# A change to a kernel

A Trainium2 kernel in raw Bass. Each change is traced through the code before it is run; then its result is given, and at the end why.

## The inputs

From the reference program:

~~~python
kernel_name = 'mk_conv_preact_d2_conv_nchw256_8f5d54'
~~~

The reference program's inputs, by name, type and shape:

~~~text
x: float32 [8, 256, 56, 56]
L0_conv_w1: float32 [128, 256]
L0_conv_b1: float32 [128]
L0_conv_w2: float32 [3136, 128]
L0_conv_b2: float32 [3136]
L1_conv_weight: float32 [256, 256, 3, 3]
L1_conv_bias: float32 [256]
L1_conv_ln_weight: float32 [256]
L1_conv_ln_bias: float32 [256]
~~~

## The kernel

This version passes the check below. Parts that the changes do not touch are left out, as marked.

~~~python
from contextlib import ExitStack
import numpy as np
import concourse.bass as bass
from concourse import mybir
B, C, HW = 8, 256, 56
PIX = HW * HW
RC = 128
K, PAD = 7, 3
TAPS = K * K
PW = HW + 2 * PAD
PN = PW * PW
ROWS = 8
NK = HW // ROWS
PX = ROWS * HW
PCH = ROWS * PW
STEPS = 2 * NK
VROWS = PW - 3
HLEN = PN - 3
G = C // 4
# ... lines 20 to 22 left out
CW = HW + 2
CN = CW * CW
KK = 9
TILES = 2 * NK
QUADS = ([("H", r, 0) for r in (0, 1, 2)] + [("V", 0, c) for c in (4, 5, 6)]
         + [("H", r, 3) for r in (4, 5, 6)] + [("V", 3, c) for c in (0, 1, 2)])
CENTRE = 12
DQ = [0, 1, 3, 4, 6, 7, 9, 10]
PQ = [2, 5, 8, 11]
# ... lines 32 to 37 stand in the diff
    kind, r, c = QUADS[q]
    return [(r * K + c + s) if kind == "H" else ((r + s) * K + c) for s in range(4)]
def build(nc, x, w1, b1, w2, b2, cw, cbias, lnw, lnb, ident_d, sel_d, mask_d, out):
# ... lines 41 to 44 left out
    AX = mybir.AxisListType.X
    xs = x.rearrange("b (h g s) r w -> b h s g (r w)", h=2, s=4)
    outs = out.rearrange("b (h g s) r w -> b h s g (r w)", h=2, s=4)
    xn_d = nc.dram_tensor("xn_padded", (B, C, PN), f32).ap()
    xns = xn_d.rearrange("b (h g s) n -> b h s g n", h=2, s=4)
    t_d = nc.dram_tensor("t_all", (B, RC, PIX), f32).ap()
    x1_d = nc.dram_tensor("x1_all", (B, 2, 128, PIX), f32).ap()
    wq_d = nc.dram_tensor("wq_all", (128, 4 * KK * 128), bf16).ap()
    nc.disable_value_cache = True
    ctx = ExitStack()
    with ctx:
        def sb(name, shape, dt=f32):
            return ctx.enter_context(nc.sbuf_tensor(name, shape, dt))
        def ps(name, shape):
            return ctx.enter_context(nc.psum_tensor(name, shape, f32))
        def sem(name):
            return ctx.enter_context(nc.semaphore(name))
        def counts(value):
            return not isinstance(value, int) or value > 0
        def view(ap, dims):
            return bass.AP(ap.tensor, ap.offset, [list(ap.ap[0])] + dims)
        shift_rows = sb("shift_rows", [128, 4, VROWS * PW])
        shift_cols = sb("shift_cols", [128, 4, HLEN])
        prod = sb("prod", [128, DRING + PRING, 4 * PX])
        w2T = sb("w2T", [128, 2, 13, 128])
        w1T = sb("w1T", [128, 2, 128])
        wt_sb = sb("wt_sb", [128, 2, PX])
        t_in = sb("t_in", [128, 2, PX])
        xres = sb("xres", [128, 2, PX])
        xc = sb("xc", [128, 2, PCH])
        raw = sb("raw", [128, 2, 2, PX])
        xn = sb("xn", [128, 2, PCH])
        t_out = sb("t_out", [128, PX])
        mask = sb("mask", [128, 128])
        ones = sb("ones", [128, 128])
        sel = sb("sel", [128, 32])
# ... lines 81 to 87 stand in the diff
        mn1 = sb("mn1", [128, B * STEPS])
        H = shift_cols[:, :, :].rearrange("p a b -> p (a b)")
        V = shift_rows[:, :, :].rearrange("p a b -> p (a b)")
        P = prod[:, :, :].rearrange("p a b -> p (a b)")
        w2_raw = H[0:G, 0:TAPS * 128]
        b2_row = H[0:1, 6272:6272 + TAPS * G]
        w1_raw = H[:, 9408:9408 + C]
        w1_ordered = H[:, 9664:9664 + C]
# ... lines 96 to 101 stand in the diff
        wq_ordered = P[:, 0:2304].bitcast(bf16)
        wqT_stage = wneg
        wt_ps = ps("wt_ps", [128, DRING, 512])
        sb_ps = ps("sb_ps", [128, 512])
# ... lines 106 to 114 stand in the diff
        setup_sb = sem("setup_sb")
        abs_sum = sem("abs_sum")
        abs_ps = sem("abs_ps")
# ... lines 118 to 121 left out
        chain0 = sem("chain0")
        chain1 = sem("chain1")
        raw_in = [sem(f"raw_in{p}") for p in range(2)]
        stat_done = sem("stat_done")
        coef_in = sem("coef_in")
# ... lines 127 to 129 left out
        coef_done = sem("coef_done")
        norm_done = sem("norm_done")
        t_ps = sem("t_ps")
        t_ready = sem("t_ready")
        xn_stored = sem("xn_stored")
        t_stored = sem("t_stored")
# ... lines 136 to 140 left out
        s_made = sem("s_made")
        d_biased = sem("d_biased")
        s_biased = sem("s_biased")
# ... lines 144 to 149 stand in the diff
        x1_stats = sem("x1_stats")
        x1_stored = sem("x1_stored")
        gsum_in = sem("gsum_in")
# ... lines 153 to 166 left out
        def linker(eng, s, base):
            n = [0]
            def link(ins):
                n[0] += 1
                ins.then_inc(s, 1)
                eng.wait_ge(s, base + n[0])
            return link
        def shifted(q, k):
            kind, r, c = QUADS[q]
            buf, pitch = (shift_cols, HLEN) if kind == "H" else (shift_rows, VROWS * PW)
            a = buf[:, 0, (ROWS * k + r) * PW + c:(ROWS * k + r) * PW + c + 1]
            return view(a, [[pitch, 4], [PW, ROWS], [1, HW]])
        def broadcast(wt):
            return view(wt, [[0, 4], [HW, ROWS], [1, HW]])
        def product(n):
            return view(prod[:, n % DRING, 0:1], [[PX, 4], [HW, ROWS], [1, HW]])
        def pool_product(n):
# ... lines 184 to 189 stand in the diff
            return V[:, par * 2 * PIX:(par + 1) * 2 * PIX].rearrange("p (h n) -> p h n", h=2)
        XQ = CN
        def xq(par):
            return H[:, par * XQ:(par + 1) * XQ].bitcast(bf16).rearrange("p (h n) -> p h n", h=2)
        HALF = PIX // 2
        def qtmp(q):
            return H[:, 2 * XQ + (q % 2) * HALF:2 * XQ + (q % 2 + 1) * HALF]
        wqT = H[:, 2 * XQ + 2 * HALF:2 * XQ + 2 * HALF + 2 * KK * 128].bitcast(bf16)
        ident2 = xc[:, 0, 0:128]
        def ybuf(slot):
            return prod[:, slot, 0:PX]
        def conv_bank(t):
            return wt_ps[:, t, 0:PX]
        block = ctx.enter_context(nc.Block())
# ... lines 204 to 218 stand in the diff
            def store_norm(b, k):
                sp.wait_ge(norm_done, b * NK + k + 1)
                o = (ROWS * k + PAD) * PW
                for h in range(2):
# ... lines 223 to 230 stand in the diff
                src = xn_d[b, h * 128:(h + 1) * 128, :]
                for s in range(4):
                    p = slice(32 * s, 32 * s + 32)
                    for dst, n, d in ((shift_rows, nv, s * PW), (shift_cols, nh, s)):
                        sp.dma_start(dst[p, :, o:o + n], src[:, o + d:o + d + n].rearrange("(g q) n -> g q n", q=4)
# ... lines 236 to 244 stand in the diff
                h, k = divmod(i, NK)
                sp.dma_start(xres[:, i % 2, :], xs[b, h, :, :, k * PX:(k + 1) * PX]).then_inc(xres_in[i % 2], 16)
            def store_x1(b, i):
                h, k = divmod(i, NK)
                s = b * STEPS + i
                sp.wait_ge(x1_ready, s + 1)
                sp.dma_start(x1_d[b, h, :, k * PX:(k + 1) * PX], xres[:, i % 2, :]).then_inc(x1_stored, 16)
            def image(b, first, last):
                for i in range(STEPS):
                    s = b * STEPS + i
                    if not last:
                        load_raw(b + 1, i)
                    if counts(s * ND):
                        sp.wait_ge(d_mult, s * ND)
                    if counts(s * NS):
                        sp.wait_ge(s_used, s * NS)
                    if not (last and i == STEPS - 1):
                        load_step(*((b, i + 1) if i + 1 < STEPS else (b + 1, 0)))
                    if i == 0 and not first:
                        load_shifted(b, 0, NK - 1)
                    elif 1 <= i <= NK:
                        load_shifted(b, 1, i - 1)
                    elif i > NK and not last:
                        load_shifted(b + 1, 0, i - NK - 1)
                    if not (first and i == 0):
                        store_x1(*((b, i - 1) if i else (b - 1, STEPS - 1)))
                    if not (last and i == STEPS - 1):
                        if counts(s):
                            sp.wait_ge(x1_stats, s)
                        if counts(s * 16):
                            sp.wait_ge(x1_stored, s * 16)
# ... lines 276 to 305 stand in the diff
            image(B - 1, False, True)
            store_x1(B - 1, STEPS - 1)
            def load_x1(b, par):
                for h in range(2):
                    sp.dma_start(x1b(par)[:, h, :], x1_d[b, h, :, :]).then_inc(x1_in[par], 16)
            sp.wait_ge(d_mult, B * STEPS * ND)
            sp.wait_ge(s_used, B * STEPS * NS)
            sp.wait_ge(x1_stored, B * STEPS * 16)
# ... lines 314 to 318 left out
            def stores(b, par, more):
                for n in range(TILES):
# ... lines 321 to 323 left out
                    sp.dma_start(outs[b, m, :, :, k * PX:(k + 1) * PX], ybuf(slot)).then_inc(y_stored[slot], 16)
# ... lines 325 to 332 left out
                stores(B - 2 + par, par, False)
            for slot in range(4):
                sp.wait_ge(y_stored[slot], B * TILES // 4 * 16)
# ... lines 336 to 359 stand in the diff
            def newton(link, var, root, inv, tmp, last):
                link(v.reciprocal(inv, root))
                link(v.tensor_tensor(tmp, inv, inv, ALU.mult))
                link(v.tensor_tensor(tmp, tmp, var, ALU.mult))
# ... lines 364 to 370 stand in the diff
                newton(link, cf[:, 8:10], cf[:, 10:12], cf[:, 12:14], cf[:, 16:18], link)
                link(v.tensor_tensor(cf[:, 18:20], cf[:, 4:6], cf[:, 12:14], ALU.mult))
                link(v.tensor_scalar_mul(cf[:, 14:16], cf[:, 18:20], -1.0))
# ... lines 374 to 380 stand in the diff
                dve.wait_ge(x1_ready, s + 1)
                at = s if isinstance(s, int) else None
                one = slice(at, at + 1) if at is not None else bass.ds(s, 1)
                v.tensor_reduce(mx1[:, one], xres[:, i % 2, :], AX, ALU.max)
                v.tensor_reduce(mn1[:, one], xres[:, i % 2, :], AX, ALU.min)
                v.bn_stats(st1[:, one, :].rearrange("p a b -> p (a b)"), xres[:, i % 2, :]).then_inc(x1_stats, 1)
            def image(b, first, last):
                for i in range(STEPS):
                    k = i % NK
                    s = b * STEPS + i
                    phase = b * 2 + i // NK
                    for n in range(ND):
                        if n == 0:
# ... lines 394 to 420 stand in the diff
                                          view(w1_raw[:, h * 128:h * 128 + 1], [[1, 4], [4, 32]]))
            last_copy.then_inc(ones_set, 1)
            where = {t: [(q, s) for q in range(13) for s, u in enumerate(quad_taps(q)) if u == t] for t in range(TAPS)}
            for r in range(K):
# ... lines 425 to 428 left out
                        last_copy = v.tensor_copy(w2T[:, :, q, 32 * s:32 * s + 32], src)
                last_copy.then_inc(setup_sb, 1)
            dve.wait_ge(setup_ps, 8)
# ... lines 432 to 442 stand in the diff
            wl = linker(dve, chain1, 0)
            wl(v.tensor_scalar(cf[:, 25:26], sb_ps[:, 64:65], 1.0 / (C * C * KK), 0.7, ALU.mult, ALU.mult))
            wl(v.tensor_scalar_mul(cf[:, 26:27], cf[:, 25:26], -1.0))
            wl(v.tensor_scalar(wq, cw_raw, cf[:, 25:26], None, ALU.is_gt))
            wl(v.tensor_scalar(wneg, cw_raw, cf[:, 26:27], None, ALU.is_lt))
            for mk in range(4):
                o = mk * KK * 128
                src = [view(a[:, o:o + 1], [[KK, 4], [4 * KK, 32], [1, KK]]) for a in (wq, wneg)]
                ins = v.tensor_tensor(view(wq_ordered[:, o:o + 1], [[32, 4], [1, 32], [128, KK]]), src[0], src[1], ALU.subtract)
            ins.then_inc(wq_ready, 1)
            dve.wait_ge(wq_stored, 16)
            image(0, True, False)
            with dve.Fori(1, B - 1) as b:
# ... lines 456 to 461 stand in the diff
            g2 = raw[:, 0, 0, 64:64 + 2 * NI]
            w = [raw[:, 0, 1, NI * n:NI * (n + 1)] for n in range(24)]
            gm, gv, root, rg, tmp, dd, e1, e2, aa, bb, mxr, mnr = w[:12]
            us, uu = w[12], w[13]
            cand = raw[:, 1, 0, 0:2 * NI]
            small = raw[:, 1, 1, :]
            dve.wait_ge(x1_stats, B * STEPS)
            dve.wait_ge(norm_done, B * NK)
            for n in range(NI):
                link(v.bn_aggr(ag[:, n, :], st1[:, n * NK:(n + 1) * NK, :]))
            link(v.tensor_reduce(mxr, mx1[:, :].rearrange("p (n k) -> p n k", k=NK), AX, ALU.max))
            link(v.tensor_reduce(mnr, mn1[:, :].rearrange("p (n k) -> p n k", k=NK), AX, ALU.min))
            link(v.tensor_copy(g2[:, 0:NI], ag[:, :, 0]))
            link(v.tensor_tensor(tmp, g2[:, 0:NI], g2[:, 0:NI], ALU.mult))
            link(v.tensor_tensor(g2[:, NI:2 * NI], tmp, ag[:, :, 1], ALU.add))
            v.nop().then_inc(gsum_in, 1)
            dve.wait_ge(gsum_ps, 1)
            link(v.tensor_copy(gm, misc_ps[:, 0:NI]))
            link(v.tensor_tensor(tmp, gm, gm, ALU.mult))
            link(v.tensor_tensor(gv, misc_ps[:, NI:2 * NI], tmp, ALU.subtract))
# ... lines 482 to 486 left out
            link(v.tensor_tensor(e1, dd, rg, ALU.mult))
            link(v.tensor_tensor(e2, dd, dd, ALU.mult))
            link(v.tensor_tensor(e2, e2, ag[:, :, 1], ALU.add))
            link(v.tensor_tensor(e2, e2, rg, ALU.mult))
            link(v.tensor_tensor(e2, e2, rg, ALU.mult))
            link(v.tensor_tensor(us[:, 0:B], e1[:, 0:NI:2], e1[:, 1:NI:2], ALU.add))
            link(v.tensor_tensor(us[:, B:2 * B], e2[:, 0:NI:2], e2[:, 1:NI:2], ALU.add))
            v.nop().then_inc(gsum_in, 1)
            dve.wait_ge(gsum_ps, 2)
            link(v.tensor_scalar_mul(uu, misc_ps[:, 64:64 + 2 * B], 1.0 / C))
            mu, v2 = uu[:, 0:B], uu[:, B:2 * B]
            link(v.tensor_tensor(tmp[:, 0:B], mu, mu, ALU.mult))
# ... lines 499 to 539 left out
            def quantise(b, q, par):
# ... lines 541 to 543 left out
                if q == 0:
                    if counts((b - 1) * TILES):
                        dve.wait_ge(conv_done, (b - 1) * TILES)
                lq(v.tensor_scalar(qtmp(q), qtmp(q), MAGIC, MAGIC, ALU.add, ALU.subtract))
                inner = xq(par)[:, h, :].rearrange("p (r c) -> p r c", c=CW)[:, 1 + 28 * half:29 + 28 * half, 1:1 + HW]
                lq(v.tensor_scalar(inner, qtmp(q).rearrange("p (r c) -> p r c", c=HW), Q_B, -Q_B, ALU.min, ALU.max))
                v.nop().then_inc(q_ready, 1)
            def outputs(b, par, more):
                for n in range(TILES):
# ... lines 553 to 555 left out
                    v.tensor_tensor(ybuf(slot), ybuf(slot), x1b(par)[:, m, k * PX:(k + 1) * PX], ALU.add).then_inc(y_ready, 1)
# ... lines 557 to 568 left out
        def _(pool):
            g = nc.gpsimd
            def image(b, first, last):
                for i in range(STEPS):
                    k = i % NK
                    s = b * STEPS + i
# ... lines 575 to 579 left out
                    rows = lambda a: a.rearrange("p (r c) -> p r c", c=HW)
                    centre = xc[:, par, :].rearrange("p (r c) -> p r c", c=PW)[:, :, PAD:PAD + HW]
                    g.tensor_tensor(rows(wt), rows(wt), centre, ALU.mult).then_inc(centre_mult, 1)
                    pool.wait_ge(centre_mult, s + 1)
                    pool.wait_ge(xres_in[par], (b * NK + i // 2 + 1) * 16)
                    g.tensor_tensor(xres[:, par, :], xres[:, par, :], wt, ALU.add).then_inc(s_used, 1)
                    for kk in (k, k + 1)[:2 if k + 1 < NK else 1]:
                        pool.wait_ge(shift_in[kk], (phase + 1) * 128)
                    for n in range(NP):
                        pool.wait_ge(s_biased, s * NS + n + 2)
                        if counts(s * NP + n + 1 - PRING):
# ... lines 591 to 596 stand in the diff
                image(b, False, False)
            image(B - 1, False, True)
        @block.scalar
        def _(act):
            a = nc.scalar
# ... lines 602 to 612 stand in the diff
                                       bias=cf[:, 14 + h:15 + h], scale=cf[:, 12 + h:13 + h])
# ... lines 614 to 622 stand in the diff
            def image(b, first, last):
                for i in range(STEPS):
                    h = i // NK
                    s = b * STEPS + i
                    for kind, n in ORDER:
                        q = quad_of(kind, n)
                        bias = b2c[:, h * 13 + q:h * 13 + q + 1]
                        if kind == "D":
                            act.wait_ge(d_made, s * ND + n + 1)
                            w = wt_ps[:, n % DRING, 0:PX]
                            a.activation(w, w, ACT.Identity, bias=bias).then_inc(d_biased, 1)
                        else:
                            act.wait_ge(s_made, s * NS + n + 1)
                            if counts(s * NS + n - 1):
                                act.wait_ge(s_used, s * NS + n - 1)
# ... lines 638 to 658 stand in the diff
                a.activation(wqT_stage[:, r * 1024:r * 1024 + n], wt_ps[:, r % 4, :].bitcast(bf16)[:, 0:n], ACT.Copy).then_inc(wq_sb, 1)
            act.wait_ge(wq_sb, 5)
# ... lines 661 to 666 left out
            w = [raw[:, 0, 1, NI * n:NI * (n + 1)] for n in range(24)]
            small = raw[:, 1, 1, :]
# ... lines 669 to 672 left out
            aa, bb, ys = raw[:, 0, 1, 8 * NI:9 * NI], raw[:, 0, 1, 9 * NI:10 * NI], small[:, 21:22]
            def affine_of(b, pairs, q, par):
                h, half = divmod(q, 2)
                act.wait_ge(x1_in[par], (pairs + 1) * 32)
                if counts(b * 4 + q - 1):
                    act.wait_ge(q_ready, b * 4 + q - 1)
                c = b * 2 + h
                one = slice(c, c + 1) if isinstance(c, int) else bass.ds(c, 1)
                src = x1b(par)[:, h, half * HALF:(half + 1) * HALF]
                a.activation(qtmp(q), src, ACT.Identity, bias=shown[:, 1, h:h + 1], scale=shown[:, 0, h:h + 1]).then_inc(act_q, 1)
            shown = raw[:, 1, 0, 64:68].rearrange("p (t h) -> p t h", t=2)
            def show(b, pairs):
                c = b * 2
                two = slice(c, c + 2) if isinstance(c, int) else bass.ds(c, 2)
                if counts(b * 4):
                    act.wait_ge(act_q, b * 4)
                a.activation(shown[:, 0, :], aa[:, two], ACT.Copy)
                a.activation(shown[:, 1, :], bb[:, two], ACT.Copy).then_inc(shown_ready, 1)
                act.wait_ge(shown_ready, b + 1)
            def outputs(b, pairs, par, more):
                for n in range(TILES):
# ... lines 694 to 697 left out
                    if counts((pairs * (2 * TILES // 4) + tile // 4) * 16):
                        act.wait_ge(y_stored[slot], (pairs * (2 * TILES // 4) + tile // 4) * 16)
                    a.activation(ybuf(slot), conv_bank(slot), ACT.Identity, bias=bias_c[:, m:m + 1], scale=ys).then_inc(y_scaled, 1)
# ... lines 701 to 715 left out
        @block.tensor
        def _(pe):
# ... lines 718 to 725 stand in the diff
                if counts(b * NK + k):
                    pe.wait_ge(t_ready, b * NK + k)
                for h in range(2):
                    inner = xn[:, h, :].rearrange("p (r c) -> p r c", c=PW)[:, :, PAD:PAD + HW]
                    ins = mm(misc_ps[:, 0:PX], w1T[:, h, :], inner, start=h == 0, stop=h == 1)
                ins.then_inc(t_ps, 1)
            def make(b, i, kind, n):
                s = b * STEPS + i
                if (kind, n) == ("D", 0):
                    pe.wait_ge(tin_in[i % 2], (b * NK + i // 2 + 1) * 16)
                lhsT = w2T[:, i // NK, quad_of(kind, n), :]
                if kind == "D":
                    if counts(s * ND + n + 1 - DRING):
                        pe.wait_ge(d_mult, s * ND + n + 1 - DRING)
                    mm(wt_ps[:, n % DRING, 0:PX], lhsT, t_in[:, i % 2, :], start=True, stop=True).then_inc(d_made, 1)
                else:
                    if counts(s * NS + n):
                        pe.wait_ge(s_biased, s * NS + n)
                    mm(sb_ps[:, 0:PX], lhsT, t_in[:, i % 2, :], start=True, stop=True).then_inc(s_made, 1)
# ... lines 745 to 751 stand in the diff
                    buf, done = DRING + n % PRING, p_added
                if start:
                    if counts(s - 1):
                        pe.wait_ge(x1_ready, s - 1)
                for j in range(4):
# ... lines 757 to 785 stand in the diff
                    pe.wait_ge(setup_sb, r - 3)
                for c in range(K):
                    t = r * K + c
                    ins = nc.tensor.transpose(wt_ps[:, r % 4, c * G:(c + 1) * G], w2_raw[:, t * 128:(t + 1) * 128], ident[0:G, 0:G])
                ins.then_inc(setup_ps, 1)
            pe.wait_ge(ones_set, 1)
            for h in range(2):
                for q in range(13):
                    taps = quad_taps(q)
                    for j in range(4):
                        o = h * 32 * TAPS + taps[j]
                        ins = mm(sb_ps[32 * j:32 * j + 32, h * 13 + q:h * 13 + q + 1], view(b2_row[:, o:o + 1], [[TAPS, 32]]),
                                 ones[0:1, 0:1], start=True, stop=True)
            ins.then_inc(setup_ps, 1)
            pe.wait_ge(ones_set, 3)
# ... lines 801 to 810 stand in the diff
            pe.wait_ge(ones_set, 2)
            for r in range(5):
                if counts(r - 3):
                    pe.wait_ge(wq_sb, r - 3)
                for n in range(8 if r < 4 else 4):
                    o = (r * 8 + n) * 128
                    src = wq_ordered[:, o:o + 128]
# ... lines 818 to 824 stand in the diff
                image(b, False, False)
            image(B - 1, False, True)
            NI = 2 * B
            small = raw[:, 1, 1, :]
            pe.wait_ge(gsum_in, 1)
            mm(misc_ps[:, 0:2 * NI], mask[:, :], raw[:, 0, 0, 64:64 + 2 * NI], start=True, stop=True).then_inc(gsum_ps, 1)
            pe.wait_ge(gsum_in, 3)
            mm(misc_ps[:, 64:64 + 2 * B], ones[:, :], raw[:, 0, 1, 12 * NI:13 * NI], start=True, stop=True).then_inc(gsum_ps, 1)
            pe.wait_ge(gsum_in, 5)
            pe.wait_ge(ident_in, 16)
            mm(misc_ps[0:1, 128:256], small[:, 16:17], ident2, start=True, stop=True).then_inc(gsum_ps, 1)
            pe.wait_ge(gsum_in, 6)
            mm(misc_ps[:, 256:257], ones[0:1, :], small[0:1, 18:19], start=True, stop=True).then_inc(gsum_ps, 1)
            def conv(b, par):
                pe.wait_ge(q_ready, (b + 1) * 4)
                for n in range(TILES):
                    k, m = divmod(n, 2)
                    slot = (TILES * par + n) % 4
                    if counts(b * TILES + n - 3):
                        pe.wait_ge(y_scaled, b * TILES + n - 3)
                    c = 0
                    for kh in range(2):
                        src = xq(par)[:, kh, :].rearrange("p (r c) -> p r c", c=CW)
                        for tap in range(KK):
                            dy, dx = divmod(tap, 3)
                            o = ((m * 2 + kh) * KK + tap) * 128
                            ins = mm(conv_bank(slot), wqT[:, o:o + 128], src[:, ROWS * k + dy:ROWS * k + dy + ROWS, dx:dx + HW],
                                     start=c == 0, stop=c == 2 * KK - 1)
                            c += 1
                    ins.then_inc(conv_done, 1)
# ... lines 855 to 883 left out
~~~

## The check

Each version is built for the chip and then run in the instruction-level simulator with its race detector on. The run must end, and the outputs must be finite and agree with the reference within bounds. A version can fail by a data race, a semaphore race, a deadlock, NaN or inf, wrong values, a read of memory that it has not written, or a refusal by the build. The simulator fills memory that was never written with NaN and refuses most reads of bytes that still belong to an earlier tile.

## Change 1, to the kernel above

~~~diff
--- before.py
+++ after.py
@@ -32,6 +32,9 @@
 ND, NP = len(DQ), len(PQ)
 NS = NP + 1
 DRING, PRING = 4, 2
+PAIR = (5, 6)
+ADDED = [n for n in range(ND) if n not in PAIR]
+NA = len(ADDED) + 1
 def quad_taps(q):
     if q == CENTRE:
         return [PAD * K + PAD] * 4
@@ -81,7 +84,7 @@
         b2c = sb("b2c", [128, 26])
         cols = sb("cols", [128, 8])
         b1c, lnw_c, lnb_c, bias_c = cols[:, 0:1], cols[:, 1:3], cols[:, 3:5], cols[:, 5:7]
-        st0 = sb("st0", [128, 2, NK, 6])
+        sums = sb("sums", [128, 4, NK])
         cf = sb("cf", [128, 32])
         st1 = sb("st1", [128, B * STEPS, 6])
         mx1 = sb("mx1", [128, B * STEPS])
@@ -96,6 +99,10 @@
         ident = P[:, 9216:9344]
         ident_b = P[:, 9344:9408].bitcast(bf16)
         zeros = V[:, 0:16 * PAD * PW]
+        x_first = V[:, 3000:3000 + 2 * PIX].rearrange("p (h n) -> p h n", h=2)
+        square_out = V[:, 9300:9300 + PIX]
+        xn_first = [H[:, 9920 + n * 2 * PCH:9920 + (n + 1) * 2 * PCH].rearrange("p (h n) -> p h n", h=2) for n in range(4)]
+        t_first = [H[:, 13888 + n * PX:13888 + (n + 1) * PX] for n in range(3)]
         cw_raw = P[:, 0:2 * C * KK]
         wq = P[:, 4608:6912].bitcast(bf16)
         wneg = P[:, 6912:9216].bitcast(bf16)
@@ -106,9 +113,16 @@
         acc_ps = ps("acc_ps", [128, 2, 512])
         misc_ps = ps("misc_ps", [128, 512])
         const_in = sem("const_in")
+        vec_in = sem("vec_in")
         w2_in = sem("w2_in")
+        x_first_in = sem("x_first_in")
+        squares_done = sem("squares_done")
+        xn_first_stored = [sem(f"xn_first_stored{n}") for n in range(4)]
+        t_first_stored = [sem(f"t_first_stored{n}") for n in range(3)]
         cw_in = sem("cw_in")
         zero_set = sem("zero_set")
+        sums_zero = sem("sums_zero")
+        squares_one = sem("squares_one")
         zero_stored = sem("zero_stored")
         ones_set = sem("ones_set")
         setup_ps = sem("setup_ps")
@@ -144,6 +158,7 @@
         d_mult = sem("d_mult")
         centre_mult = sem("centre_mult")
         s_used = sem("s_used")
+        pair_sum = sem("pair_sum")
         d_added = sem("d_added")
         p_added = sem("p_added")
         x1_ready = sem("x1_ready")
@@ -184,6 +199,9 @@
             return view(prod[:, DRING + n % PRING, 0:1], [[PX, 4], [HW, ROWS], [1, HW]])
         ORDER = [("D", 0), ("D", 1), ("S", 0), ("D", 2), ("S", 1), ("D", 3), ("S", 2), ("D", 4), ("D", 5), ("S", 3),
                  ("D", 6), ("D", 7), ("S", 4)]
+        AHEAD = 6
+        def first_bank(k):
+            return misc_ps[:, 0:PX] if k % 2 == 0 else acc_ps[:, 1, 0:PX]
         def quad_of(kind, n):
             return DQ[n] if kind == "D" else (PQ[n - 1] if n else CENTRE)
         def x1b(par):
@@ -204,15 +222,10 @@
         @block.sync
         def _(sp):
             def load_raw(b, j):
-                if j >= 2 and j - 2 < NK:
-                    if counts(b * NK + (j - 2) + 1):
-                        sp.wait_ge(stat_done, b * NK + (j - 2) + 1)
-                elif j >= 2:
-                    if counts(b * NK + (j - 2 - NK) + 1):
-                        sp.wait_ge(norm_done, b * NK + (j - 2 - NK) + 1)
+                if 2 <= j < NK + 2:
+                    sp.wait_ge(stat_done, (b - 1) * NK + (j - 2) + 1)
                 else:
-                    if counts(b * NK - 1 + j):
-                        sp.wait_ge(norm_done, b * NK - 1 + j)
+                    sp.wait_ge(norm_done, b * NK + (j - 2 - NK if j >= 2 else j - 2) + 1)
                 k = j % NK
                 for h in range(2):
                     sp.dma_start(raw[:, j % 2, h, :], xs[b, h, :, :, k * PX:(k + 1) * PX]).then_inc(raw_in[j % 2], 16)
@@ -223,8 +236,25 @@
                     sp.dma_start(xns[b, h, :, :, o:o + PCH], xn[:, h, :]).then_inc(xn_stored, 16)
                 sp.wait_ge(t_ready, b * NK + k + 1)
                 sp.dma_start(t_d[b, :, k * PX:(k + 1) * PX], t_out[:, :]).then_inc(t_stored, 16)
-            def load_shifted(b, h, k, first=False):
-                sp.wait_ge(xn_stored, (b * NK + k + 1) * 32)
+            def store_first(k):
+                sp.wait_ge(norm_done, k + 1)
+                o = (ROWS * k + PAD) * PW
+                for h in range(2):
+                    sp.dma_start(xns[0, h, :, :, o:o + PCH], xn_first[k % 4][:, h, :]).then_inc(xn_first_stored[k % 4], 16)
+                sp.wait_ge(t_ready, k + 1)
+                sp.dma_start(t_d[0, :, k * PX:(k + 1) * PX], t_first[k % 3]).then_inc(t_first_stored[k % 3], 16)
+            def wait_norm_stored(b, k):
+                if isinstance(b, int) and b == 0:
+                    sp.wait_ge(xn_first_stored[k % 4], (k // 4 + 1) * 32)
+                else:
+                    sp.wait_ge(xn_stored, ((b - 1) * NK + k + 1) * 32)
+            def wait_t_stored(b, k):
+                if isinstance(b, int) and b == 0:
+                    sp.wait_ge(t_first_stored[k % 3], (k // 3 + 1) * 16)
+                else:
+                    sp.wait_ge(t_stored, ((b - 1) * NK + k + 1) * 16)
+            def load_shifted(b, h, k):
+                wait_norm_stored(b, k)
                 o = k * PCH
                 nv = PCH if k < NK - 1 else VROWS * PW - o
                 nh = PCH if k < NK - 1 else HLEN - o
@@ -236,9 +266,9 @@
                                      ).then_inc(shift_in[k], 16)
             def load_step(b, i):
                 h, k = divmod(i, NK)
-                sp.wait_ge(t_stored, (b * NK + k + 1) * 16)
+                wait_t_stored(b, k)
                 sp.dma_start(t_in[:, i % 2, :], t_d[b, :, k * PX:(k + 1) * PX]).then_inc(tin_in[i % 2], 16)
-                sp.wait_ge(xn_stored, (b * NK + k + 1) * 32)
+                wait_norm_stored(b, k)
                 o = (ROWS * k + PAD) * PW
                 sp.dma_start(xc[:, i % 2, :], xns[b, h, :, :, o:o + PCH]).then_inc(xc_in[i % 2], 16)
             def load_xres(b, i):
@@ -276,30 +306,33 @@
                         load_xres(*((b, i + 1) if i + 1 < STEPS else (b + 1, 0)))
                     if i >= NK and not last:
                         store_norm(b + 1, i - NK)
+            for h in range(2):
+                sp.dma_start(x_first[:, h, :], xs[0, h, :, :, :]).then_inc(x_first_in, 16)
             for dst, src in ((sel[:, :], sel_d), (mask[:, :], mask_d), (ident, ident_d), (w1_raw, w1),
                              (b1c, b1.rearrange("(p o) -> p o", o=1))):
                 sp.dma_start(dst, src).then_inc(const_in, 16)
+            sp.dma_start(w2_raw.rearrange("g (p r) -> g p r", r=128), w2.rearrange("(g p) r -> g p r", p=TAPS)).then_inc(w2_in, 16)
+            sp.dma_start(b2_row, b2.rearrange("(a n) -> a n", a=1)).then_inc(w2_in, 16)
             for dst, src in ((lnw_c, lnw), (lnb_c, lnb), (bias_c, cbias)):
                 v = src.rearrange("(h g s o) -> h s g o", h=2, s=4, o=1)
                 for h in range(2):
-                    sp.dma_start(dst[:, h:h + 1], v[h], allow_slow_non_contiguous=True).then_inc(const_in, 16)
-            sp.dma_start(w2_raw.rearrange("g (p r) -> g p r", r=128), w2.rearrange("(g p) r -> g p r", p=TAPS)).then_inc(w2_in, 16)
-            sp.dma_start(b2_row, b2.rearrange("(a n) -> a n", a=1)).then_inc(w2_in, 16)
+                    sp.dma_start(dst[:, h:h + 1], v[h], allow_slow_non_contiguous=True).then_inc(vec_in, 16)
             sp.wait_ge(zero_set, 1)
             allrows = xn_d.rearrange("b c n -> (b c) n").rearrange("(p q) n -> p q n", q=16)
             for o in (0, PN - PAD * PW):
                 sp.dma_start(allrows[:, :, o:o + PAD * PW], zeros.rearrange("p (q n) -> p q n", q=16)).then_inc(zero_stored, 16)
-            for j in range(STEPS):
-                load_raw(0, j)
-                if j > NK:
-                    store_norm(0, j - NK - 1)
-            store_norm(0, NK - 1)
+            cws = cw.rearrange("(m g s) i a b -> m s g (i a b)", m=2, s=4)
+            for m in range(2):
+                sp.dma_start(cw_raw[:, m * C * KK:(m + 1) * C * KK], cws[m]).then_inc(cw_in, 16)
+            for k in range(NK):
+                store_first(k)
             sp.wait_ge(zero_stored, 32)
             sp.wait_ge(setup_sb, 9)
             for k in range(NK):
                 load_shifted(0, 0, k)
-            load_step(0, 0)
-            load_xres(0, 0)
+                if k == 1:
+                    load_step(0, 0)
+                    load_xres(0, 0)
             image(0, True, False)
             with sp.Fori(1, B - 1) as b:
                 image(b, False, False)
@@ -336,24 +369,14 @@
         @block.vector
         def _(dve):
             v = nc.vector
-            NL0 = 13
-            def stats(b, k):
-                dve.wait_ge(raw_in[k % 2], (b * NK + k // 2 + 1) * 32)
-                v.bn_stats(st0[:, 0, k, :], raw[:, k % 2, 0, :])
-                v.bn_stats(st0[:, 1, k, :], raw[:, k % 2, 1, :]).then_inc(stat_done, 1)
+            NL0 = 10
             def coef_a(b):
+                dve.wait_ge(stat_done, b * NK)
+                v.tensor_reduce(cf[:, 0:4], sums[:, :, :], AX, ALU.add).then_inc(coef_in, 1)
+            def coef_b(b):
                 link = linker(dve, chain0, b * NL0)
-                dve.wait_ge(stat_done, (b + 1) * NK)
-                v.memset(cf[:, 31:32], 0.0)
-                v.bn_aggr(cf[:, 20:22], st0[:, 0, :, :])
-                link(v.bn_aggr(cf[:, 22:24], st0[:, 1, :, :]))
-                link(v.tensor_copy(cf[:, 0:2], cf[:, 20:24:2]))
-                link(v.tensor_tensor(cf[:, 16:18], cf[:, 0:2], cf[:, 0:2], ALU.mult))
-                v.tensor_tensor(cf[:, 2:4], cf[:, 16:18], cf[:, 21:24:2], ALU.add).then_inc(coef_in, 1)
-            def coef_b(b):
-                link = linker(dve, chain0, b * NL0 + 3)
                 dve.wait_ge(coef_ps, b + 1)
-                link(v.tensor_copy(cf[:, 4:8], misc_ps[:, 0:4]))
+                link(v.tensor_scalar_mul(cf[:, 4:8], misc_ps[:, 0:4], 1.0 / PIX))
                 link(v.tensor_tensor(cf[:, 16:18], cf[:, 4:6], cf[:, 4:6], ALU.mult))
                 link(v.tensor_tensor(cf[:, 18:20], cf[:, 6:8], cf[:, 16:18], ALU.subtract))
                 v.tensor_scalar_add(cf[:, 8:10], cf[:, 18:20], GN_EPS).then_inc(var_ready, 1)
@@ -364,7 +387,7 @@
                 link(v.tensor_scalar(tmp, tmp, -0.5, 1.5, ALU.mult, ALU.add))
                 last(v.tensor_tensor(inv, inv, tmp, ALU.mult))
             def coef_c(b):
-                link = linker(dve, chain0, b * NL0 + 6)
+                link = linker(dve, chain0, b * NL0 + 3)
                 dve.wait_ge(std_ready, b + 1)
                 if counts(b * NK):
                     dve.wait_ge(norm_done, b * NK)
@@ -374,7 +397,7 @@
                 v.nop().then_inc(coef_done, 1)
             def finish(b, i):
                 s = b * STEPS + i
-                dve.wait_ge(d_added, (s + 1) * ND)
+                dve.wait_ge(d_added, (s + 1) * NA)
                 dve.wait_ge(p_added, (s + 1) * NP)
                 dve.wait_ge(s_used, s * NS + 1)
                 v.tensor_tensor(xres[:, i % 2, :], acc_ps[:, i % 2, 0:PX], xres[:, i % 2, :], ALU.add).then_inc(x1_ready, 1)
@@ -394,27 +417,37 @@
                             for kk in (k, k + 1)[:2 if k + 1 < NK else 1]:
                                 dve.wait_ge(shift_in[kk], (phase + 1) * 128)
                         dve.wait_ge(d_biased, s * ND + n + 1)
-                        if counts(s * ND + n + 1 - DRING):
-                            dve.wait_ge(d_added, s * ND + n + 1 - DRING)
+                        if n < DRING and n % DRING != PAIR[0] % DRING:
+                            before = (s - 1) * NA + (ADDED + [PAIR[1]]).index(n + DRING) + 1
+                            if counts(before):
+                                dve.wait_ge(d_added, before)
+                        elif n >= DRING:
+                            dve.wait_ge(d_added, s * NA + n - DRING + 1)
                         v.tensor_tensor(product(n), broadcast(wt_ps[:, n % DRING, 0:PX]), shifted(DQ[n], k), ALU.mult
                                         ).then_inc(d_mult, 1)
+                        if n == 1 and i == NK and not last:
+                            coef_c(b + 1)
                         if n == 1 and not (first and i == 0):
                             finish(*((b, i - 1) if i else (b - 1, STEPS - 1)))
-                        if last:
-                            continue
-                        if n == 0 and i == NK:
-                            coef_b(b + 1)
-                        if n == 3 and i == NK:
-                            coef_c(b + 1)
-                        if n == 5 and i < NK:
-                            stats(b + 1, i)
-                        if n == 5 and i == NK - 1:
+                        if n == 4 and i == NK - 1 and not last:
                             coef_a(b + 1)
-            v.memset(zeros, 0.0).then_inc(zero_set, 1)
-            v.memset(ones[:, :], 1.0)
-            v.memset(xn[:, :, :], 0.0).then_inc(ones_set, 1)
-            if counts(11 * 16):
-                dve.wait_ge(const_in, 11 * 16)
+                    dve.wait_ge(d_mult, s * ND + PAIR[1] + 1)
+                    two = [prod[:, n % DRING, :] for n in PAIR]
+                    v.tensor_tensor(two[1], two[0], two[1], ALU.add).then_inc(pair_sum, 1)
+                    if i == NK - 1 and not last:
+                        coef_b(b + 1)
+            v.memset(sums[:, :, :], 0.0).then_inc(sums_zero, 1)
+            dve.wait_ge(sums_zero, 1)
+            dve.wait_ge(x_first_in, 32)
+            for h in range(2):
+                ins = v.tensor_reduce(sums[:, h, 0:1], x_first[:, h, :], AX, ALU.add)
+            ins.then_inc(squares_done, 1)
+            dve.wait_ge(squares_done, 2)
+            v.tensor_reduce(cf[:, 0:4], sums[:, :, :], AX, ALU.add).then_inc(coef_in, 1)
+            coef_b(0)
+            coef_c(0)
+            dve.wait_ge(const_in, 80)
+            dve.wait_ge(ones_set, 1)
             v.tensor_copy(ident_b, ident).then_inc(ones_set, 1)
             for h in range(2):
                 last_copy = v.tensor_copy(view(w1_ordered[:, h * 128:h * 128 + 1], [[32, 4], [1, 32]]),
@@ -432,11 +465,6 @@
             v.tensor_copy(b2c[:, :], sb_ps[:, 0:26]).then_inc(setup_sb, 1)
             dve.wait_ge(setup_ps, 9)
             v.tensor_copy(w1T[:, :, :].rearrange("p a b -> p (a b)"), acc_ps[:, 0, 0:256]).then_inc(setup_sb, 1)
-            for k in range(NK):
-                stats(0, k)
-            coef_a(0)
-            coef_b(0)
-            coef_c(0)
             dve.wait_ge(cw_in, 32)
             v.tensor_reduce(cf[:, 24:25], cw_raw, AX, ALU.add, apply_absolute_value=True).then_inc(abs_sum, 1)
             dve.wait_ge(abs_ps, 1)
@@ -456,6 +484,7 @@
                 image(b, False, False)
             image(B - 1, False, True)
             finish(B - 1, STEPS - 1)
+            dve.wait_ge(vec_in, 96)
             link = linker(dve, chain1, 4)
             NI = 2 * B
             ag = raw[:, 0, 0, 0:2 * NI].rearrange("p (n t) -> p n t", t=2)
@@ -591,6 +620,11 @@
                             pool.wait_ge(p_added, s * NP + n + 1 - PRING)
                         g.tensor_tensor(pool_product(n), broadcast(wt_sb[:, (i + n + 1) % 2, :]), shifted(PQ[n], k), ALU.mult
                                         ).then_inc(s_used, 1)
+            g.memset(zeros, 0.0).then_inc(zero_set, 1)
+            for n in range(4):
+                g.memset(xn_first[n], 0.0)
+            g.memset(ones[:, :], 1.0)
+            g.memset(xn[:, :, :], 0.0).then_inc(ones_set, 1)
             pool.wait_ge(wq_stored, 16)
             image(0, True, False)
             with pool.Fori(1, B - 1) as b:
@@ -602,11 +636,10 @@
             def normalise(b, k):
                 j = NK + k
                 act.wait_ge(coef_done, b + 1)
-                act.wait_ge(raw_in[j % 2], (b * NK + j // 2 + 1) * 32)
-                if counts((b * NK + k) * 32):
-                    act.wait_ge(xn_stored, (b * NK + k) * 32)
-                if counts(b * NK + k):
-                    act.wait_ge(t_ps, b * NK + k)
+                act.wait_ge(raw_in[j % 2], ((b - 1) * NK + j // 2 + 1) * 32)
+                if counts((b - 1) * NK + k):
+                    act.wait_ge(xn_stored, ((b - 1) * NK + k) * 32)
+                act.wait_ge(t_ps, b * NK + k)
                 for h in range(2):
                     inner = xn[:, h, :].rearrange("p (r c) -> p r c", c=PW)[:, :, PAD:PAD + HW]
                     ins = a.activation(inner, raw[:, j % 2, h, :].rearrange("p (r c) -> p r c", c=HW), ACT.Identity,
@@ -614,9 +647,35 @@
                 ins.then_inc(norm_done, 1)
             def bias_t(b, k):
                 act.wait_ge(t_ps, b * NK + k + 1)
-                if counts((b * NK + k) * 16):
-                    act.wait_ge(t_stored, (b * NK + k) * 16)
+                if counts((b - 1) * NK + k):
+                    act.wait_ge(t_stored, ((b - 1) * NK + k) * 16)
                 a.activation(t_out[:, :], misc_ps[:, 0:PX], ACT.Identity, bias=b1c).then_inc(t_ready, 1)
+            def stats(b, k):
+                act.wait_ge(raw_in[k % 2], ((b - 1) * NK + k // 2 + 1) * 32)
+                if k == 0:
+                    if counts((b - 1) * NK):
+                        act.wait_ge(t_stored, (b - 1) * NK * 16)
+                if counts((b - 1) * NK + k):
+                    act.wait_ge(stat_done, (b - 1) * NK + k)
+                for h in range(2):
+                    r = raw[:, k % 2, h, :]
+                    a.activation(t_out[:, :] if h == 0 else misc_ps[:, 0:PX], r, ACT.Identity, accum_out=sums[:, h, k:k + 1])
+                    ins = a.activation(r, r, ACT.Square, accum_out=sums[:, 2 + h, k:k + 1])
+                ins.then_inc(stat_done, 1)
+            def normalise_first(k):
+                if k >= 4:
+                    act.wait_ge(xn_first_stored[k % 4], 32)
+                    act.wait_ge(t_ps, k - 3)
+                for h in range(2):
+                    inner = xn_first[k % 4][:, h, :].rearrange("p (r c) -> p r c", c=PW)[:, :, PAD:PAD + HW]
+                    ins = a.activation(inner, x_first[:, h, k * PX:(k + 1) * PX].rearrange("p (r c) -> p r c", c=HW),
+                                       ACT.Identity, bias=cf[:, 14 + h:15 + h], scale=cf[:, 12 + h:13 + h])
+                ins.then_inc(norm_done, 1)
+            def bias_first(k):
+                act.wait_ge(t_ps, k + 1)
+                if k >= 3:
+                    act.wait_ge(t_first_stored[k % 3], k // 3 * 16)
+                a.activation(t_first[k % 3], first_bank(k), ACT.Identity, bias=b1c).then_inc(t_ready, 1)
             def root(b):
                 act.wait_ge(var_ready, b + 1)
                 a.activation(cf[:, 10:12], cf[:, 8:10], ACT.Sqrt).then_inc(std_ready, 1)
@@ -638,21 +697,30 @@
                             a.activation(wt_sb[:, (i + n) % 2, :], sb_ps[:, 0:PX], ACT.Identity, bias=bias).then_inc(s_biased, 1)
                         if last:
                             continue
-                        if (kind, n) == ("D", 3) and i == NK:
+                        if (kind, n) == ("D", 2) and i == NK:
                             root(b + 1)
-                        if (kind, n) == ("D", 5) and i >= NK:
+                        if (kind, n) == ("D", 3) and i < NK:
+                            stats(b + 1, i)
+                        if (kind, n) == ("D", 4) and i >= NK:
                             normalise(b + 1, i - NK)
-                    if not last and i >= NK:
-                        bias_t(b + 1, i - NK)
-            cws = cw.rearrange("(m g s) i a b -> m s g (i a b)", m=2, s=4)
-            for m in range(2):
-                act.dma_start(cw_raw[:, m * C * KK:(m + 1) * C * KK], cws[m]).then_inc(cw_in, 16)
+                        if (kind, n) == ("D", 6) and i >= NK:
+                            bias_t(b + 1, i - NK)
+            act.wait_ge(sums_zero, 1)
+            act.wait_ge(x_first_in, 32)
+            for h in range(2):
+                if h == 1:
+                    act.wait_ge(squares_one, 1)
+                ins = a.activation(square_out, x_first[:, h, :], ACT.Square, accum_out=sums[:, 2 + h, 0:1])
+                ins.then_inc(squares_done if h else squares_one, 1)
             root(0)
             act.wait_ge(ones_set, 1)
-            act.wait_ge(setup_sb, 9)
+            act.wait_ge(const_in, 80)
+            act.wait_ge(coef_done, 1)
+            normalise_first(0)
             for k in range(NK):
-                normalise(0, k)
-                bias_t(0, k)
+                if k + 1 < NK:
+                    normalise_first(k + 1)
+                bias_first(k)
             for r in range(5):
                 n = 1024 if r < 4 else 512
                 act.wait_ge(wq_ps, r + 1)
@@ -718,8 +786,6 @@
             mm = nc.tensor.matmul
             def group_mean(b):
                 pe.wait_ge(coef_in, b + 1)
-                if counts(b * NK):
-                    pe.wait_ge(t_ready, b * NK)
                 mm(misc_ps[:, 0:4], mask[:, :], cf[:, 0:4], start=True, stop=True).then_inc(coef_ps, 1)
             def make_t(b, k):
                 pe.wait_ge(norm_done, b * NK + k + 1)
@@ -745,7 +811,10 @@
             def add(b, i, kind, n, start, stop):
                 s = b * STEPS + i
                 if kind == "D":
-                    pe.wait_ge(d_mult, s * ND + n + 1)
+                    if n == PAIR[1]:
+                        pe.wait_ge(pair_sum, s + 1)
+                    else:
+                        pe.wait_ge(d_mult, s * ND + n + 1)
                     buf, done = n % DRING, d_added
                 else:
                     pe.wait_ge(s_used, s * NS + n + 2)
@@ -757,29 +826,32 @@
                     ins = mm(acc_ps[32 * j:32 * j + 32, i % 2, 0:PX], sel[:, :], prod[:, buf, j * PX:(j + 1) * PX],
                              start=start, stop=stop)
                 ins.then_inc(done, 1)
-            SEQ = [("w", 0, "D", 3), ("a", "D", 0), ("w", 0, "S", 2), ("w", 0, "D", 4), ("a", "D", 1), ("w", 0, "D", 5),
-                   ("a", "D", 2), ("a", "P", 0), ("w", 0, "S", 3), ("w", 0, "D", 6), ("a", "D", 3), ("w", 0, "D", 7),
-                   ("a", "D", 4), ("a", "P", 1), ("w", 0, "S", 4), ("w", 1, "D", 0), ("a", "D", 5), ("t",),
-                   ("w", 1, "D", 1), ("a", "D", 6), ("a", "P", 2), ("w", 1, "S", 0), ("w", 1, "D", 2),
-                   ("a", "D", 7), ("a", "P", 3), ("w", 1, "S", 1)]
+            SEQ = [("w", 0, "S", 2), ("w", 0, "D", 4), ("w", 0, "D", 5), ("a", "D", 0), ("a", "D", 1),
+                   ("w", 0, "S", 3), ("w", 0, "D", 6), ("t",), ("a", "P", 0), ("a", "D", 2),
+                   ("w", 0, "D", 7), ("w", 0, "S", 4), ("a", "P", 1), ("a", "D", 3),
+                   ("w", 1, "D", 0), ("g",), ("w", 1, "D", 1), ("a", "D", 4), ("a", "P", 2),
+                   ("w", 1, "S", 0), ("w", 1, "D", 2), ("a", "D", 7),
+                   ("w", 1, "S", 1), ("w", 1, "D", 3), ("a", "P", 3), ("a", "D", 6)]
             def image(b, first, last):
                 for i in range(STEPS):
-                    if i == NK and not last:
-                        group_mean(b + 1)
                     for e in SEQ:
+                        if e[0] == "g":
+                            if i == NK - 1 and not last:
+                                group_mean(b + 1)
+                            continue
                         if e[0] == "t":
                             if i >= NK and not last:
                                 make_t(b + 1, i - NK)
                         elif e[0] == "a":
-                            add(b, i, e[1], e[2], e[1:] == ("D", 0), e[1:] == ("P", 3))
+                            add(b, i, e[1], e[2], e[1:] == ("D", 0), e[1:] == ("D", 6))
                         elif e[1] == 0:
                             make(b, i, e[2], e[3])
                         elif i + 1 < STEPS:
                             make(b, i + 1, e[2], e[3])
                         elif not last:
                             make(b + 1, 0, e[2], e[3])
-            if counts(11 * 16):
-                pe.wait_ge(const_in, 11 * 16)
+            pe.wait_ge(const_in, 80)
+            group_mean(0)
             pe.wait_ge(w2_in, 32)
             for r in range(K):
                 if counts(r - 3):
@@ -801,10 +873,15 @@
             for h in range(2):
                 ins = nc.tensor.transpose(acc_ps[:, 0, h * 128:(h + 1) * 128], w1_ordered[:, h * 128:(h + 1) * 128], ident[:, :])
             ins.then_inc(setup_ps, 1)
-            group_mean(0)
             pe.wait_ge(setup_sb, 9)
             for k in range(NK):
-                make_t(0, k)
+                pe.wait_ge(norm_done, k + 1)
+                if k >= 2:
+                    pe.wait_ge(t_ready, k - 1)
+                for h in range(2):
+                    inner = xn_first[k % 4][:, h, :].rearrange("p (r c) -> p r c", c=PW)[:, :, PAD:PAD + HW]
+                    ins = mm(first_bank(k), w1T[:, h, :], inner, start=h == 0, stop=h == 1)
+                ins.then_inc(t_ps, 1)
             pe.wait_ge(abs_sum, 1)
             mm(sb_ps[:, 64:65], ones[:, :], cf[:, 24:25], start=True, stop=True).then_inc(abs_ps, 1)
             pe.wait_ge(wq_ready, 1)
@@ -818,7 +895,7 @@
                     ins = nc.tensor.transpose(wt_ps[:, r % 4, :].bitcast(bf16)[:, n * 128:(n + 1) * 128], src, ident_b)
                 ins.then_inc(wq_ps, 1)
             pe.wait_ge(wq_sb, 5)
-            for kind, n in ORDER[:5]:
+            for kind, n in ORDER[:AHEAD]:
                 make(0, 0, kind, n)
             image(0, True, False)
             with pe.Fori(1, B - 1) as b:
~~~

### Trace

1. Hunks in order.
- Constants: PAIR=(5,6), ADDED=[0,1,2,3,4,7], NA=7.
- `st0` becomes `sums`. New aliases: x_first and square_out in V; xn_first (4 slots) and t_first (3 slots) in H.
- New semaphores: vec_in, x_first_in, the two `*_first_stored` lists, squares_*, sums_zero, pair_sum.
- SP: load_raw waits, store_first, stored-waits, head order, cw load.
- DVE: statistics leave, coef_* move, head sums, pair sum, d_added counts. Pool: memsets.
- ACT: stats, normalise_first, bias_first. PE: SEQ, group_mean, pair wait, head banks.

2. Alias ranges. V holds 4*59*62=14632: zeros 0–2976, x_first 3000–9272, square_out 9300–12436, disjoint. H holds 4*3841=15364: w2_raw to 6272, b2_row to 9408, w1 to 9920, xn_first 9920–13888 (992 each), t_first 13888–15232. All fit. `sums` is 28 floats where `st0` was 84, so space shrinks.

3. Head statistics. `dve.wait_ge(squares_done, 2)` needs one increment from ACT and one from DVE, which closes the four sums columns. Columns 1..6 are zeroed, and ACT waits `sums_zero`. `1.0 / PIX` turns the masked sums into means. chain0: coef_b has 3 links, coef_c has 5+2; 10 = NL0.

4. Head deadlock? SP's `zero_set` comes from Pool's first memset. PE waits `const_in` 80 (five DMAs) and coef_in, then issues group_mean(0); DVE coef_b follows, ACT root(0), then coef_c. DVE setup comes after and PE feeds it. ACT normalise_first(4) waits xn_first_stored[0] at 32, issued after norm_done 1, and t_ps 1. bias_first(3) waits t_first_stored[0] at 16. No cycle. vec_in reaches 6*16=96.

5. Head PSUM. Even k uses misc_ps, odd k uses acc_ps bank 1. At k=2 PE waits t_ready 1; at k=3, t_ready 2. misc_ps[0:4] was read by coef_b before coef_done, and norm_done 1 lies behind that. Image 0 step 1 reuses acc bank 1 after `wq_sb` 5, whose increments stand behind bias_first on ACT. Ordered.

6. Pair sum and ring. Add order per step is D0,D1,P0,D2,P1,D3,D4,P2,D7,P3,D6, so d_added positions are D0..D4=1..5, D7=6, D6=7. Next-step D0 waits (s-1)*7+5 (D4), D2 waits 7 (D6), D3 waits 6 (D7), all matching. D4..D7 wait s*7+1..4. D1 reuses slot 1, last read by the pair sum on DVE itself, an in-order queue with D0 between. The pair sum waits d_mult s*8+7, so D5 and D6 have landed. PE add D6 reads slot 2 after pair_sum. Start is D0 and stop is D6; finish waits (s+1)*7. The counts hold.

7. SEQ. The ahead part is D0,D1,S0,D2,S1,D3, equal to ORDER[:6]; the rest S2,D4,D5,S3,D6,D7,S4 follows ORDER. Next-step D3 waits d_mult (s+1)*8, i.e. D7's product, needing d_added 4, already added. `("g",)` at i=6 waits coef_in, which DVE gives after D4 once ACT's stats at D3 finish. coef_c at i=7 waits root, at D2 on ACT, made the step before. No cycle.

8. Image statistics. raw_in counts (b-1)*7+k//2+1 match loads starting at image 1. load_raw j=8 waits stat_done for k=6; j=9 waits norm_done for k=0; next image's j=0 waits norm_done b*7-1. Reuse of t_out waits t_stored, and `stat_done` separates stats rounds. misc_ps: group_mean waits coef_in, behind every stats write. Closed.

9. Padding: Pool zeroes xn_first and xn before `ones_set`; ACT waits it before normalise_first. Closed.

10. SP at the head's end. After store_first(0..6) come `zero_stored`, `setup_sb` and load_shifted(0,0,k), which writes shift_cols, the memory that H aliases. For k=0, n=496 and group 3 starts at 3*3841=11523, so H 11523–12019 is written on every partition block. That covers xn_first[1] (10912–11904) from 11523 and xn_first[2] (11904–12896) up to 12019. Are their last readers finished?

11. ACT and PE: SP passed `t_ready` 7, behind all norm and matmul work. The stores are another matter. xn_first[1] is read by k=1 and k=5; xn_first[2] by k=2 and k=6. load_shifted(0,0,0) waits only `xn_first_stored[0]` at (0//4+1)*32=32, which is k=0's store. ACT's waits before slots 1 and 2 are rewritten are also 32, covering k=1 and k=2. Nothing reached by then waits xn_first_stored[1] or [2] at 64; those waits come at k=5 and k=6.

12. Does the SP queue order them? The Trainium skill's DMA page says completion is not FIFO per issuing engine: only within one ring does a later completion imply earlier reads have finished, and nothing orders the 16 engines. The store's DRAM side `xns[0, h]` has slowest dim s=4 against 128 partitions, giving 4 engines; the shift load has 32 against 32, giving 16. They do not share the same split, so ring order cannot close it.

13. Timing at k=6: its xn stores issue at norm_done 7. SP then waits for one matmul pair and one activation (t_ready 7), issues the t store and goes straight to the shift load. The skill puts a DMA's fixed cost near 2 µs, so the stores can still be in flight. k=1 likewise writes 12019–12515 of xn_first[2]. At k=4, 13507–14003 crosses t_first[0] (13888–14336), whose k=6 store needs t_first_stored[0]=48; load_step(0,0) asked only 16.

14. Does DRAM order hide it? Padded rows read at k=0 are 0..10, produced by the pads and store 0, both waited; that concerns xn_d, not the SBUF source of stores 5 and 6.

15. Forecast. Semaphore counts, ring, banks and values hold on the printed lines. The one open place is SP's shift_cols write over xn_first and t_first slots whose last stores have no completion wait: a data race, met as image 0's shifted loads begin. The remaining doubt is whether the detector credits same-queue DMAs with order.

Verdict before the run: it fails with a data race (chance of passing: 30 in 100).

### Result

The version failed with a data race.

~~~text
RaceCondition: Single-core race (core 0)
WRITE(shift_cols) without proper synchronization with prior op READ(shift_cols) that updates xn_first_stored1 to 64, but this WRITE only waited on xn_first_stored1 >= 32. Both are SDMA packets (numbered per (queue, engine) ring, over the whole run, in the order their producers registered them): prior is packets on HWDGE queue of SP (qSPDynamicHW) engines 0,1,2,3 (#35 on engine 0); current is packets on HWDGE queue of SP (qSPDynamicHW) engines 0,1,2,3,4,5,6,7,8,9,10,11,12,13,14,15 (#41 on engine 0): the two DMAs spray these bytes over their engines differently (or the simulator does not know wh [cut]
Prior Instruction I-99 :  SP DMACopy out=[dt.float32@xn_padded_set+494698:[[3844, 4], [15376, 32], [1, 496]]] in=[dt.float32@shift_cols_set+11408:[[15364, 128], [1, 1], [1, 496]]] queue=qSPDynamicHW mode=Copy oob_is_err=True cce_op=AluOpType.bypass single_packet=False ant_dge_precooked=False  update:S[xn_first_stored1]+=16
Current Instruction I-111 :  SP DMACopy out=[dt.float32@shift_cols_set:[[15364, 32], [3841, 4], [1, 496]]] in=[dt.float32@xn_padded_set:[[3844, 128], [1, 1], [1, 496]]] queue=qSPDynamicHW mode=Copy oob_is_err=True cce_op=AluOpType.bypass single_packet=False ant_dge_precooked=False  update:S[shift_in0]+=16
~~~

## Trying a fix

Steps 10 to 13 found it: I-99 is the k=5 store, raising `xn_first_stored1` to 64; I-111 is `load_shifted(0, 0, 0)`, and the wait was only 32. The message is cut. All seven staging slots need their final store counts before `shift_cols` is written.

~~~diff
--- before.py
+++ after.py
@@ -328,4 +328,8 @@
                 store_first(k)
             sp.wait_ge(zero_stored, 32)
+            for k in range(NK - 4, NK):
+                wait_norm_stored(0, k)
+            for k in range(NK - 3, NK):
+                wait_t_stored(0, k)
             sp.wait_ge(setup_sb, 9)
             for k in range(NK):
~~~

k=3..6 asks 32, 64, 64, 64 on slots 3, 0, 1, 2; k=4..6 asks 32, 32, 48 on the `t_first` slots 1, 2, 0. These are the totals of stores already issued, so no new cycle arises, and every load over H follows them. The later, smaller waits stay true. What remains is a second fault hidden behind this race, in the image loop or the moved statistics. Chance of passing: 85 in 100.

The patched version failed with a data race.

~~~text
RaceCondition: Single-core race (core 0)
WRITE(prod) without proper synchronization with prior op READ(prod) which is DVE instruction #90, but this WRITE is only synchronized with DVE instructions through #88.
Prior Instruction I-4244 : DVE TensorTensor wait:S[d_mult]>=7 out=[dt.float32@prod_set+3584:[[10752, 128], [1, 1792]]] in=[dt.float32@prod_set+1792:[[10752, 128], [1, 1792]], dt.float32@prod_set+3584:[[10752, 128], [1, 1792]]] op=AluOpType.add  update:S[pair_sum]++1
Current Instruction I-4251 : DVE TensorTensor wait:S[d_biased]>=10 out=[dt.float32@prod_set+1792:[[10752, 128], [1, 1792]]] in=[dt.float32@wt_ps_set+512:[[2048, 128], [0, 4], [1, 448]], dt.float32@shift_cols_set+558:[[15364, 128], [3841, 4], [62, 8], [1, 56]]] op=AluOpType.mult  update:S[d_mult]++1
~~~

### A second try, on top of the first

The SP race is gone; a second fault that it hid now shows. I-4244, DVE #90, is image 0's first pair sum: it waits `d_mult` 7 and reads slot 1 (offset 1792) and slot 2 (3584). I-4251 is the next step's D1 product, writing slot 1 after `d_biased` 10. `n % DRING != PAIR[0] % DRING` leaves n=1 without any ring wait, and D0 stands between without one that covers #90; DVE is synchronised with itself only through #88. Step 6 credited the in-order queue, which the detector does not accept here. D1 needs the previous step's pair sum complete, so it must wait `pair_sum` at s. D2 already gets this through D6's add, and D5's overwrite follows D1's add.

~~~diff
--- before.py
+++ after.py
@@ -428,4 +428,6 @@
                         elif n >= DRING:
                             dve.wait_ge(d_added, s * NA + n - DRING + 1)
+                        elif counts(s):
+                            dve.wait_ge(pair_sum, s)
                         v.tensor_tensor(product(n), broadcast(wt_ps[:, n % DRING, 0:PX]), shifted(DQ[n], k), ALU.mult
                                         ).then_inc(d_mult, 1)
~~~

Only n=1 reaches the new branch. Each step raises `pair_sum` once, so s names exactly the previous step's sum, in the loop and across images too; s=0 skips it. That sum stands earlier in the same queue and needs nothing later, so no deadlock arises. PE's wait for s+1 is unchanged. Later steps have not yet run, so another unsynchronised reuse, likeliest around `group_mean` and the moved statistics, is the remaining doubt. Chance of passing: 80 in 100.

The patched version passed the check.

The run confirms both patches together; it was not run on a chip. The waits cure both faults. The first "All seven staging slots need" is too wide: `xn_first[0]` is first met at k=4 (9666–10162), behind that load's own wait of 64. Nor does "every load over H" follow: `w2_raw` loads earlier. Given up: shifted loads beginning while the last stores, `t_first` ones included, still run.

## Why change 1 failed

A DMA that overwrites a store's source must come after something that shows that store's reads finished, such as a wait for that store's full count, its own or one ordered before it, unless each byte is read and written in the same ring, where a later packet's write comes after an earlier packet's read. Step 12's page of the Trainium skill is the source of the rule; nothing orders DMAs across the 16 engines. Before the change `store_norm` read `xn` and `t_out`, buffers outside `shift_cols`. On a chip (not run) the load could overwrite rows not yet read and corrupt `xn_d`.

The runs showed a second rule: the check wants a wait or an explicit drain before a DVE write over a slot that an earlier DVE instruction still counts as reading, even with another DVE instruction between the two. Before the change PE alone read the DVE products, and every D product from the ring's first reuse on waited for that read through `d_added`. The pair sum made DVE itself the last reader of slot 1 in a step, and the new branch dropped D1's wait. No run shows that a chip would meet this second race; the added wait puts the order that the check asks for into the code.

The trace in hindsight. The forecast of a race was right. Steps 10 to 12 decided it: the overlap, the wait of 32 against the needed 64, and the different engine splits. Step 12 has one false number, "32 against 32": the load's printed source has 128 as its slowest dimension against 32 in the destination; the split is still 16. The result settles step 15's doubt whether same-queue DMAs get credit for order: not when they spray differently. Step 13's second overlap, 13507–14003 against `t_first[0]`, recounts correctly, but no run tested it alone; the patched version has waits for it. Step 6 was wrong to close D1's reuse of slot 1 on "an in-order queue with D0 between", and step 15 to say that the ring holds and that only one place is open: the first try's run reported that reuse, and the patched version waits `pair_sum` there.

To carry over. When a change puts a DMA store's source in memory that a later load refills, add up both ranges and look for a wait on the last store's full count before the load; issue from the same queue does not order DMAs split over different engines. When a change moves a buffer's last reader to another instruction, move the overwriting write's wait to that reader as well, even on the same engine.
